# A change to a kernel

A Trainium2 kernel in raw Bass. Each change is traced through the code before it is run; then its result is given, and at the end why.

## The inputs

From the reference program:

~~~python
kernel_name = 'mk_perceiver_d1_seqx_r4_e59c96'
~~~

The reference program's inputs, by name, type and shape:

~~~text
x: float32 [2, 256, 256]
ctx_1024: float32 [2, 4096, 256]
itok_BxS_0_255: int32 [2, 256]
L0_xattn_Wqkv: float32 [4, 768, 256]
L0_xattn_bqkv: float32 [4, 768]
L0_xattn_Wo: float32 [4, 256, 256]
L0_xattn_bo: float32 [4, 256]
L0_xattn_Wq_c: float32 [4, 256, 256]
L0_xattn_Wkv_c: float32 [4, 512, 256]
L0_xattn_Wo_c: float32 [4, 256, 256]
L0_xattn_Wg: float32 [4, 1024, 256]
L0_xattn_Wu: float32 [4, 1024, 256]
L0_xattn_Wd: float32 [4, 256, 1024]
L0_xattn_n1: float32 [4, 256]
L0_xattn_n2: float32 [4, 256]
L0_xattn_n3: float32 [4, 256]
L0_xattn_nf: float32 [256]
L0_attn_wq: float32 [256, 256]
L0_attn_wkv: float32 [512, 256]
L0_attn_wo: float32 [256, 256]
L0_attn_gamma: float32 [256]
L0_attn_beta: float32 [256]
L0_ffn_w_gate: float32 [1024, 256]
L0_ffn_w_up: float32 [1024, 256]
L0_ffn_w_down: float32 [256, 1024]
~~~

## The kernel

This version passes the check below. Parts that the changes do not touch are left out, as marked.

~~~python
import math
from contextlib import ExitStack
import concourse.bass as bass
from concourse import mybir
F32 = mybir.dt.float32
F32R = mybir.dt.float32r
BF16 = mybir.dt.bfloat16
I32 = mybir.dt.int32
ALU = mybir.AluOpType
ACT = mybir.ActivationFunctionType
AX_X = mybir.AxisListType.X
P = 128
B, L, D = 2, 256, 256
H, HD = 16, 16
NL = 4
S_CTX = 4096
LOOKBACK = 128
F = 1024
QT = L // P
KT = D // P
HT = H // KT
FT = F // P
NBLK = S_CTX // P
RMS_EPS, LN_EPS = 1e-6, 1e-5
NEG = -1e30
NO_MAX = 3e38
MAGIC = 12582912.0
# ... lines 28 to 30 left out
WC_G, WC_U, WC_D, WC_N = 0, KT * F, 2 * KT * F, 2 * KT * F + FT * D
C_ID, C_CAUSAL, C_PAR, C_COS, C_SIN, C_IOTA, C_BAND = 0, 128, 256, 258, 290, 322, 450
C_HALF = 450 + QT * 128
# ... lines 34 to 36 left out
SG_H = 4
STRIP = 32
# ... lines 39 to 41 left out
RING = 3
ABS_CHUNKS = 4
NORMS = 3
GRP = [(q, r) for q in range(QT) for r in range(SG_H)]
# ... lines 46 to 51 stand in the diff
        return False, b, min(j, 1), (range(4), range(2), range(2, 4))[j]
    return True, (r - SELF_ROUNDS) // 2, None, range(2) if r % 2 == 0 else range(2, 4)
def cross_head(s, a):
    return 8 * (s % 2) + 2 * a + s // 2
def max_row(s):
    return (HD if s // 2 == 0 else 0) + s % 2
HIDDEN = [(b, f) for b in range(B) for f in range(FT)]
HIDDEN_BESIDE = [(0, 0), (1, FT - 1)]
HIDDEN_QUAD = [u for u in HIDDEN if u not in HIDDEN_BESIDE]
def perceiver(nc, x_in, ctx_in, seg_in, wa_in, wb_in, wc_in, nrm_in, bias_in, vec_in, wt_in, wf_in, const_in, out):
    stack = ExitStack()
    with stack:
        def sb(name, shape, dt=F32):
            return stack.enter_context(nc.sbuf_tensor(name, shape, dt))
        def ps(name, n):
            return stack.enter_context(nc.psum_tensor(name, [P, n], F32))
        def sem(name):
            return stack.enter_context(nc.semaphore(name))
        X0 = sb("X0", [P, 4, D])
        XE = sb("XE", [P, 4, D + 2])
        HE = sb("HE", [P, 4, D + 2])
        X, hs = XE[:, :, 0:D], HE[:, :, 0:D]
# ... lines 74 to 78 left out
        bias = sb("bias", [P, 4 * D])
        vec = bias[:, 0:3 * D]
        WT = WAB[:, 0:KT * 4 * D]
# ... lines 82 to 86 left out
        identB = sb("identB", [P, P], BF16)
        causB = sb("causB", [P, P], BF16)
# ... lines 89 to 109 left out
        XQ = [QO[:, b, :] for b in range(B)]
# ... lines 111 to 116 left out
        oT = [sb(f"oT{b}", [P, KT, L]) for b in range(B)]
# ... lines 118 to 143 left out
        bst = sb("bst", [P, 8, QT, 6])
        mv = sb("mv", [P, 8, QT, 2])
        lve = sb("lve", [P, 8, QT])
        lrs = sb("lrs", [P, 8, QT])
        ones = sb("ones", [P, P])
# ... lines 149 to 155 stand in the diff
        xq = XQ[0].bitcast(BF16).rearrange("p (t n) -> p t n", t=4)
        xqT = [XQ[1][:, b * 256:(b + 1) * 256].bitcast(BF16).rearrange("p (k n) -> p k n", k=KT) for b in range(B)]
        am = sb("am", [P, 4, 4])
        am2 = sb("am2", [P, 4, 4])
        sgu = sb("sgu", [P, 4, 3])
# ... lines 161 to 165 left out
        c_ld, seg_ld, vec_ld = sem("c_ld"), sem("seg_ld"), sem("vec_ld")
        x_ld = [sem(f"x_ld{b}") for b in range(B)]
        wa_ld, wb_ld, wc_ld, nrm_ld, bias_ld = sem("wa_ld"), sem("wb_ld"), sem("wc_ld"), sem("nrm_ld"), sem("bias_ld")
        wt_ld, wf_ld, ct_ld, g_ct_ld = sem("wt_ld"), sem("wf_ld"), sem("ct_ld"), sem("g_ct_ld")
        d_full = [sem(f"d_full{i}") for i in range(DBANKS)]
        d_free = [sem(f"d_free{i}") for i in range(DBANKS)]
        consts_set, pads_set, nb_set, seg_set = sem("consts_set"), sem("pads_set"), sem("nb_set"), sem("seg_set")
        ss_set, ms_set, rstd_set, h_set, x_set, x_kept = ([sem(f"{n}{b}") for b in range(B)] for n in ("ss_set", "ms_set", "rstd_set", "h_set", "x_set", "x_kept"))
        cos_set, sin_set, qr_set, xbo_set = ([sem(f"{n}{b}") for b in range(B)] for n in ("cos_set", "sin_set", "qr_set", "xbo_set"))
        s_full, s_max, t_full, t_exp, causal_set, rl_set = (
            sem(n) for n in ("s_full", "s_max", "t_full", "t_exp", "causal_set", "rl_set"))
        mask_cmp, mask_set = sem("mask_cmp"), sem("mask_set")
        wh_set, wl_set, hh_set, hx_set = (sem(n) for n in ("wh_set", "wl_set", "hh_set", "hx_set"))
        g_rel, g_cmp, g_mask, g_kv_full, g_kv_set, g_kt_full, g_kt_set = (
            sem(n) for n in ("g_rel", "g_cmp", "g_mask", "g_kv_full", "g_kv_set", "g_kt_full", "g_kt_set"))
        g_init, g_s_full, g_bmax, g_max, g_exp, g_t_full, g_t_copied, g_pv_done = (
            sem(n) for n in ("g_init", "g_s_full", "g_bmax", "g_max", "g_exp", "g_t_full", "g_t_copied", "g_pv_done"))
        g_dm, g_nmr, g_al, g_lr, g_lsum, g_scaled, g_added, g_rl, g_out = (
            sem(n) for n in ("g_dm", "g_nmr", "g_al", "g_lr", "g_lsum", "g_scaled", "g_added", "g_rl", "g_out"))
        sg_set, gu_full, hid_set = sem("sg_set"), sem("gu_full"), sem("hid_set")
        ln_var, ln_rstd, an_set, xn_set, beta_set, xq_set = ([sem(f"{n}{b}") for b in range(B)] for n in
            ("ln_var", "ln_rstd", "an_set", "xn_set", "beta_set", "xq_set"))
        x_part = [sem(f"x_part{b}") for b in range(B)]
        v_step, key_sin_set = sem("v_step"), sem("key_sin_set")
        qe_set = [sem(f"qe_set{b}") for b in range(B)]
        ws_full, sig_set, wpv_done, vz_set, band_set = sem("ws_full"), sem("sig_set"), sem("wpv_done"), sem("vz_set"), sem("band_set")
        qg_full, qg_free, qu_full, qu_free = sem("qg_full"), sem("qg_free"), sem("qu_full"), sem("qu_free")
        gq_scale_set, gq_scaled = sem("gq_scale_set"), sem("gq_scaled")
# ... lines 194 to 199 stand in the diff
        half = const[:, C_HALF:C_HALF + 2]
        row = const[:, C_ROW:C_ROW + 4]
        cos = const[:, C_COS:C_COS + QT * HD].rearrange("p (t d) -> p t d", t=QT)
        sin = const[:, C_SIN:C_SIN + QT * HD].rearrange("p (t d) -> p t d", t=QT)
# ... lines 204 to 210 left out
        Wd = WC[:, WC_D:WC_N].rearrange("p (k n) -> p k n", k=FT)
        Wt = WT.rearrange("p (w k n) -> p w k n", w=4, k=KT)
# ... lines 213 to 218 left out
        def next_bank(l, use):
            uses[l, use] = len(uses)
        def bank(l, use):
            return psD[uses[l, use] % DBANKS]
        def full(l, use):
            return d_full[uses[l, use] % DBANKS]
        def free(l, use):
            return d_free[uses[l, use] % DBANKS]
        def filled(l, use):
            return full(l, use), uses[l, use] // DBANKS + 1
        def free_for(l, use):
            return free(l, use), uses[l, use] // DBANKS + 1
        def emptied(l, use):
            return free(l, use), uses[l, use] // DBANKS + 2
# ... lines 233 to 246 left out
        def block_of(b, t, w, s):
            at = ((t * 2 + w) * H + SG_H * s) * STRIP
            return QKRF[b][:, at:at + P]
        def GU(t):
            return AQ[t // 2][:, (t % 2) * 2048:(t % 2) * 2048 + F]
        def GR(t):
            return AQ[t // 2][:, (t % 2) * 2048 + F:(t % 2) * 2048 + 2 * F]
        def GQ(t):
            return AT[t // 2][:, :, :].rearrange("p f n -> p (f n)").bitcast(BF16)[:, (t % 2) * 2048:(t % 2) * 2048 + F]
        def GQT(t):
            return AT[t // 2][:, :, :].rearrange("p f n -> p (f n)").bitcast(BF16)[:, (t % 2) * 2048 + F:(t % 2) * 2048 + 2 * F]
        block = stack.enter_context(nc.Block())
        @block.tensor
        def _(pe):
# ... lines 261 to 321 left out
            def scores(l, r):
# ... lines 323 to 350 left out
                for n, s in enumerate(ss):
                    for q in range(QT) if cross else (t,):
                        at, keys = ((2 * n + q) * P, P) if cross else (n * (t + 1) * P, (t + 1) * P)
# ... lines 354 to 370 left out
            def scores_T(l, r):
# ... lines 372 to 385 left out
                else:
                    for n, s in enumerate(ss):
                        for k in range(t + 1):
                            at = (n * (t + 1) + k) * P
# ... lines 390 to 393 left out
            def pv(l, r):
# ... lines 395 to 403 left out
                pe.wait_ge(*free_for(l, use))
# ... lines 405 to 410 left out
                else:
                    for k in range(t + 1):
                        for n, s in enumerate(ss):
                            at = (n * (t + 1) + k) * P
                            for a in range(4):
                                mm = pe.matmul(bank(l, use)[rows(a), n * P:(n + 1) * P], VA[b][:, k, SG_H * s + a, :],
                                               T[:, a, at:at + P], start=(at == 0), stop=True, skip_group_check=True)
                mm.then_inc(full(l, use), 1)
            def outputs_T(l, r):
# ... lines 420 to 422 left out
                next_bank(l, use)
                pe.wait_ge(*free_for(l, use))
                blocks = [2 * n + q for q in range(QT) for n in range(2)] if cross else range(len(ss))
                for n, m in enumerate(blocks):
                    mm = pe.transpose(bank(l, use)[:, n * P:(n + 1) * P], OA[:, m * P:(m + 1) * P], ident)
                mm.then_inc(full(l, use), 1)
# ... lines 429 to 431 left out
            def out_proj(l, b, use, W, source):
                next_bank(l, use)
                pe.wait_ge(*emptied(l, source))
                pe.wait_ge(*free_for(l, use))
# ... lines 436 to 441 stand in the diff
                use = f"qc{b}"
                next_bank(l, use)
                pe.wait_ge(*free_for(l, use))
                for m in range(KT):
                    mm = project(l, use, m * L, lambda k: Wqc[:, k, m * P:(m + 1) * P], lambda k: hT[b][:, k, :])
                mm.then_inc(full(l, use), 1)
            def cross_kv(l, b):
# ... lines 449 to 451 left out
                next_bank(l, use)
                pe.wait_ge(*free_for(l, use))
                project(l, use, 0, lambda k: CT[:, k, b, :], lambda k: Wkv[:, k, D:2 * D]).then_inc(full(l, use), 1)
            def cross_kT(l, b):
# ... lines 456 to 458 left out
                next_bank(l, use)
                pe.wait_ge(*free_for(l, use))
                for m in range(KT):
                    mm = project(l, use, m * P, lambda k: Wkv[:, k, m * P:(m + 1) * P], lambda k: CT[:, k, b, :], P)
                mm.then_inc(full(l, use), 1)
            def pick(i):
                return identB[:, rows(i)]
            def causal_strips():
                pe.wait_ge(consts_set, 1)
                next_bank(0, "mc")
                pe.wait_ge(*free_for(0, "mc"))
# ... lines 470 to 473 left out
                mm.then_inc(full(0, "mc"), 1)
            def query_mask_strips(i):
# ... lines 476 to 478 left out
                pe.wait_ge(*free_for(0, use))
# ... lines 480 to 482 left out
                mm.then_inc(full(0, use), 1)
# ... lines 484 to 503 left out
            def all_blocks(l, b):
                before = list(uses)[-DBANKS:]
                read = quad_reads(range(4))
                with pe.Fori(0, nb) as j:
# ... lines 508 to 524 left out
                    for i in range(NGRP + 2):
                        if i < NGRP:
# ... lines 527 to 530 left out
                            pe.matmul(S.rearrange("p (s k) -> p s k", s=4), identB[:, :],
                                      maskG[:, q, :].unsqueeze(1).broadcast_to([P, 4, P]), start=True, stop=False,
                                      skip_group_check=True)
                            for s in range(4):
                                mm = pe.matmul(S[:, s * P:(s + 1) * P], QKT[b][rows(r), s, q * P:(q + 1) * P],
                                               QKT[b][rows(r), s, L:L + P], start=False, stop=True,
                                               skip_group_check=True)
# ... lines 538 to 558 left out
            def gate_up(l, b, f):
# ... lines 560 to 563 left out
                if (b, f) in HIDDEN_BESIDE:
                    next_bank(l, f"gu{b}{f}")
                    pe.wait_ge(*free_for(l, f"gu{b}{f}"))
                    done = full(l, f"gu{b}{f}")
                else:
                    m = quad_hidden(l, b, f)
                    quad_free(hid_set, m + 1, [m % 4])
                    done = gu_full
# ... lines 572 to 637 left out
            def window_pv(b, r):
                use, n = f"pw{b}", b * WROUNDS + r
                if r == 0:
                    next_bank(NL, use)
                    pe.wait_ge(*free_for(NL, use))
# ... lines 643 to 646 left out
                for k in range(KT):
                    for e in range(2):
                        for q0, q1, _, j in WINDOW[r]:
                            at = (2 * k + e) * P + q0 % P
                            for a in range(4):
                                mm = pe.matmul(bank(NL, use)[rows(a), k * L + q0:k * L + q1],
                                               VP[b][:, j, e, k * P + a * STRIP:k * P + (a + 1) * STRIP],
                                               T[:, a, at:at + q1 - q0], start=(r == k == e == 0), stop=True,
                                               skip_group_check=True)
                mm.then_inc(wpv_done if r == 0 else full(NL, use), 1)
            def rounded_T(b):
                use = f"fn{b}"
                next_bank(NL, use)
                pe.wait_ge(xq_set[b], 2)
                pe.wait_ge(*free_for(NL, use))
                for k in range(KT):
                    for t in range(QT):
                        mm = pe.transpose(bank(NL, use)[:, :].bitcast(BF16)[:, k * L + t * P:k * L + (t + 1) * P],
                                          xq[:, 2 * b + t, k * P:(k + 1) * P], identB[:, :])
                mm.then_inc(full(NL, use), 1)
            def quantised_gate_up(t, j):
# ... lines 668 to 670 left out
                for w, ready in enumerate((qg_full, qu_full)):
                    Wx = WQ[w].rearrange("p (k n) -> p k n", k=KT)
                    for k in range(KT):
                        mm = pe.matmul(QB[j][w], xqT[t // 2][:, k, (t % 2) * P:(t % 2 + 1) * P],
                                       Wx[:, k, j * 512:(j + 1) * 512], start=(k == 0), stop=(k == KT - 1))
                    mm.then_inc(ready, 1)
            def hidden_T(t):
                next_bank(NL, f"gT{t}")
                pe.wait_ge(gq_set, t + 1)
                pe.wait_ge(*free_for(NL, f"gT{t}"))
                for f in range(FT):
# ... lines 682 to 695 stand in the diff
                pe.wait_ge(asum_set, 3 * ABS_CHUNKS)
                pe.wait_ge(pool_set, 1)
                pe.wait_ge(*free_for(NL, "sum"))
                pe.matmul(bank(NL, "sum")[:, 0:3 * ABS_CHUNKS], ones[:, :], asum[:, :], start=True, stop=True)\
                  .then_inc(full(NL, "sum"), 1)
            def layer(l, further):
# ... lines 702 to 708 left out
                out_proj(l, 0, "wo0", Wo, "oT0")
# ... lines 710 to 889 left out
            def rest(further):
# ... lines 891 to 1044 left out
                down(NL - 1, 1, range(4, FT))
# ... lines 1046 to 1056 left out
                window_pv(0, 1)
                window_scores(1, 0)
                out_proj(NL, 0, "mwo0", Wt[:, 3, :, :], "pw0")
                window_scores(1, 1)
# ... lines 1061 to 1067 stand in the diff
                quantised_gate_up(1, 0)
                quantised_gate_up(1, 1)
# ... lines 1070 to 1083 stand in the diff
            with pe.If(nb < 1):
                rest(False)
            with pe.Else():
                uses.clear()
# ... lines 1088 to 1091 left out
        def _(sp):
            for b in range(B):
                sp.dma_start(X0[:, 2 * b:2 * b + 2, :], x_in[:, 2 * b:2 * b + 2, :]).then_inc(x_ld[b], 16)
# ... lines 1095 to 1097 left out
            sp.dma_start(bias[:, :], bias_in[0:1, :].broadcast_to([P, 4 * D])).then_inc(bias_ld, 16)
# ... lines 1099 to 1103 left out
            sp.wait_ge(*filled(0, "mq3"))
            sp.wait_ge(*filled(0, "mk3"))
# ... lines 1106 to 1113 left out
            for l in range(NL - 1):
# ... lines 1115 to 1118 left out
                sp.dma_start(bias[:, :], bias_in[l + 1:l + 2, :].broadcast_to([P, 4 * D])).then_inc(bias_ld, 16)
                sp.wait_ge(*filled(l, "wo1"))
# ... lines 1121 to 1123 left out
                sp.wait_ge(*filled(l, "cwo1"))
# ... lines 1125 to 1127 left out
                sp.wait_ge(*filled(l, "y1"))
# ... lines 1129 to 1143 left out
        def _(act):
            def squares(l, i, b):
                for t in range(QT):
# ... lines 1147 to 1150 left out
                    a = nc.scalar.activation(HE[:, 2 * b + t, 0:D + 1], XE[:, 2 * b + t, 0:D + 1], ACT.Square,
                                             scale=1.0 / math.sqrt(D), accum_out=ms[:, i * B + b, t:t + 1])
# ... lines 1153 to 1158 left out
            def key_strips(l, b):
                use = f"tk{b}"
                act.wait_ge(*filled(l, use))
                for s in range(4):
                    m = s % 2
                    a = nc.scalar.activation(QKT[b][:, s, L:L + P], bank(l, use)[:, m * P:(m + 1) * P], ACT.Identity,
                                             scale=half[:, s // 2:s // 2 + 1], bias=row[:, s:s + 1])
# ... lines 1166 to 1236 left out
            def band_strips(r):
                use = f"mw{r}"
                act.wait_ge(*filled(NL, use))
                nc.scalar.activation(maskQ[:, r, :], bank(NL, use)[:, :], ACT.Copy).then_inc(free(NL, use), 1)
# ... lines 1241 to 1244 left out
            def sum_abs(n):
                if n == 0:
                    act.wait_ge(wf_ld, 16)
                    act.wait_ge(hid_set, (NL - 1) * len(HIDDEN_QUAD))
                    act.wait_ge(*emptied(NL - 2, f"gu1{FT - 1}"))
                else:
                    act.wait_ge(asum_set, n)
                w, at = n // ABS_CHUNKS, n % ABS_CHUNKS * 512
                nc.scalar.activation(SG[:, :, :].rearrange("p a n -> p (a n)"), WF[:, w, at:at + 512],
                                     ACT.Abs, accum_out=asum[:, n:n + 1]).then_inc(asum_set, 1)
            def window_q(b):
                act.wait_ge(*filled(NL, f"wq{b}"))
# ... lines 1257 to 1259 left out
                a.then_inc(free(NL, f"wq{b}"), 1)
            def window_v(b):
                act.wait_ge(vz_set, 1)
                act.wait_ge(*filled(NL, f"wv{b}"))
                for e in range(2):
                    at = slice(e * HD, (e + 1) * HD)
                    a = nc.scalar.activation(VP[b][:, 0:2, e, :].rearrange("p j (g c) -> p j g c", c=STRIP)[:, :, :, at],
                                             bank(NL, f"wv{b}")[:, :].rearrange("p (j g c) -> p j g c", j=2, c=STRIP)[:, :, :, at],
                                             ACT.Copy)
                a.then_inc(free(NL, f"wv{b}"), 1)
            def sigmoid_table():
                nc.scalar.activation(warm[:, :], mhalf[:, 0:1], ACT.Sigmoid)
            def sigmoids(n):
# ... lines 1273 to 1275 left out
                elif n == 3:
                    act.wait_ge(*filled(NL, "pw0"))
                nc.scalar.activation(PTR[:, n % 2, :], QD[:, :], ACT.Sigmoid).then_inc(sig_set, 1)
            def ternary(n):
                w, at, size = (n, 0, 2048) if n < 2 else (2, (n - 2) * 1024, 1024)
                act.wait_ge(tern_step, w + 1)
                if n == 0:
                    act.wait_ge(*filled(NL - 1, "cwo1"))
                if n == 2:
                    act.wait_ge(wl_set, NL * B * FT)
# ... lines 1286 to 1297 stand in the diff
                self_strips(l, 1, 1, 0)
                strip_outputs(l, 2)
                copy_oT(l, 0, "oT0")
                query_max_strips(l, 3)
# ... lines 1302 to 1439 left out
            def rest(further):
# ... lines 1441 to 1596 left out
                ternary(1)
# ... lines 1598 to 1600 left out
                sigmoids(3)
                window_v(1)
                ternary(2)
                copy_oT(NL, 1, "pw1")
# ... lines 1605 to 1621 stand in the diff
                rest(True)
        @block.vector
        def _(dve):
            steps = [0]
            def done(ins):
                steps[0] += 1
                ins.then_inc(v_step, 1)
                dve.wait_ge(v_step, steps[0])
            def first_mean_square(b):
                dve.wait_ge(ln_var[b], 1)
                done(dve.reciprocal(ms[:, b, :], lve[:, b, :]))
                done(dve.tensor_tensor(ms[:, b, :], ms[:, b, :], mv[:, b, :, 1], ALU.mult))
                dve.tensor_scalar(ms[:, b, :], ms[:, b, :], RMS_EPS, None, ALU.add).then_inc(ms_set[b], 1)
            def normalise(l, i, b):
                dve.wait_ge(rstd_set[b], l * NORMS + i + 1)
                for t in range(QT):
                    dve.tensor_scalar(hs[:, 2 * b + t, :], X[:, 2 * b + t, :], rstd[:, i * B + b, t:t + 1], None,
                                      ALU.mult).then_inc(h_set[b], 1)
            def weigh_T(l, i, b):
                use = f"n{i}{b}"
                dve.wait_ge(nrm_ld, l * 16 + 16)
                dve.wait_ge(*filled(l, use))
                for k in range(KT):
                    v = dve.tensor_scalar(hT[b][:, k, :], bank(l, use)[:, k * L:(k + 1) * L],
                                          nrm[:, i * KT + k:i * KT + k + 1], None, ALU.mult)
                v.then_inc(free(l, use), 1)
            def biased_qk(l, b, t):
# ... lines 1649 to 1651 left out
                dve.wait_ge(*filled(l, use))
                dve.scalar_tensor_tensor(QK[b][:, t, :], bank(l, use)[:, :], (rstd if l else rs0)[:, b, t:t + 1], bias[:, 0:2 * D], ALU.mult, ALU.add)\
                   .then_inc(free(l, use), 1)
            def biased_v(l, b):
# ... lines 1656 to 1658 left out
                dve.wait_ge(*filled(l, use))
# ... lines 1660 to 1663 left out
                v.then_inc(free(l, use), 1)
# ... lines 1665 to 1670 left out
            def key_sines(b, t):
                half = HD // 2
# ... lines 1673 to 1687 left out
            def maxima(l, r):
# ... lines 1689 to 1691 left out
                if cross:
                    at = max_row(ss[0])
# ... lines 1694 to 1802 left out
            def layernorm_stats(n, b, src):
                if n < B:
                    dve.wait_ge(x_ld[b], 16)
                for t in range(QT):
                    v = dve.bn_stats(bst[:, n, t, :], src[:, 2 * b + t, :])
                done(v)
                for t in range(QT):
                    v = dve.bn_aggr(mv[:, n, t, :], bst[:, n, t, :])
                done(v)
                dve.tensor_scalar(lve[:, n, :], mv[:, n, :, 1], LN_EPS, None, ALU.add).then_inc(ln_var[b], 1)
            def layernorm_apply(n, b, src, dst, last):
                dve.wait_ge(ln_rstd[b], n // B + 1)
                for t in range(QT):
                    v = dve.tensor_scalar(dst[:, 2 * b + t, :], src[:, 2 * b + t, :], mv[:, n, t, 0:1],
                                          lrs[:, n, t:t + 1], ALU.subtract, ALU.mult)
                last(v)
            def centre(b):
                for t in range(QT):
                    v = dve.tensor_scalar(hs[:, 2 * b + t, :], X0[:, 2 * b + t, :], mv[:, b, t, 0:1], None, ALU.subtract)
                v.then_inc(x_set[b], 1)
            def first_scale(b):
                dve.wait_ge(ln_rstd[b], 1)
# ... lines 1825 to 1829 left out
            def quantise_scales(t, n, src, which):
                a = (am, am2)[which]
                done(dve.tensor_reduce(a[:, t:t + n, 0], src, AX_X, ALU.max, apply_absolute_value=True))
                done(dve.tensor_scalar(a[:, t:t + n, 3], a[:, t:t + n, 0], 1e-5, 1.0 / 127.0, ALU.max, ALU.mult))
                done(dve.reciprocal(a[:, t:t + n, 2], a[:, t:t + n, 3]))
            def add_layers(b):
# ... lines 1836 to 1840 left out
                done(v)
            def window_T(b):
                dve.wait_ge(*filled(NL, f"an{b}"))
                dve.tensor_copy(hT[b][:, :, :].rearrange("p k n -> p (k n)"), bank(NL, f"an{b}")[:, :])\
                   .then_inc(free(NL, f"an{b}"), 1)
            def window_k(b):
                dve.wait_ge(*filled(NL, f"wk{b}"))
                dve.tensor_copy(kTs[b][:, :, :].rearrange("p k n -> p (k n)"), bank(NL, f"wk{b}")[:, :])\
                   .then_inc(free(NL, f"wk{b}"), 1)
            def window_middle_v(b):
                dve.wait_ge(vz_set, 1)
                dve.wait_ge(*filled(NL, f"wm{b}"))
                for e in range(2):
                    at = slice(e * HD, (e + 1) * HD)
                    v = dve.tensor_copy(VP[b][:, 2, e, :].rearrange("p (g c) -> p g c", c=STRIP)[:, :, at],
                                        bank(NL, f"wm{b}")[:, 0:D].rearrange("p (g c) -> p g c", c=STRIP)[:, :, at])
                v.then_inc(free(NL, f"wm{b}"), 1)
            def window_sum(b):
                use = f"mwo{b}"
                dve.wait_ge(*filled(NL, use))
                dve.tensor_tensor(X[:, 2 * b:2 * b + 2, :], hs[:, 2 * b:2 * b + 2, :], tiles(bank(NL, use)[:, :]), ALU.add)\
                   .then_inc(free(NL, use), 1)
                dve.wait_ge(*emptied(NL, use))
            def window_gamma(b):
                for t in range(QT):
# ... lines 1866 to 1871 stand in the diff
                for t in range(QT):
                    v = dve.scalar_tensor_tensor(X0[:, 2 * b + t, :], hs[:, 2 * b + t, :], lrs[:, 4 + b, t:t + 1],
                                                 X0[:, 2 * b + t, :], ALU.mult, ALU.add)
                done(v)
            def round_tokens(b):
                ts = (2 * b, 2 * b + 1)
                quantise_scales(b * 2, 2, hs[:, 2 * b:2 * b + 2, :], 0)
                for t in ts:
                    v = dve.tensor_scalar(hs[:, t, :], hs[:, t, :], am[:, t, 2:3], MAGIC, ALU.mult, ALU.add)
# ... lines 1881 to 1895 stand in the diff
                                         sgu[:, t, 1:2], GR(t)[:, j * 512:(j + 1) * 512], ALU.mult, ALU.mult)\
# ... lines 1897 to 1913 stand in the diff
            def means():
                dve.wait_ge(*filled(NL, "sum"))
                dve.tensor_reduce(awsum[:, :], bank(NL, "sum")[:, 0:3 * ABS_CHUNKS].rearrange("p (w c) -> p w c", w=3), AX_X,
# ... lines 1917 to 1922 stand in the diff
                dve.tensor_copy(bandB[:, :, :], band).then_inc(band_set, 1)
                dve.wait_ge(mask_cmp, 1)
                dve.tensor_tensor(maskB[:, :, :], mA0, mB0, ALU.add).then_inc(mask_set, 1)
            def layer(l, further):
# ... lines 1927 to 2090 left out
            def rest(further):
# ... lines 2092 to 2253 left out
                layernorm_stats(2, 0, X0)
# ... lines 2255 to 2257 left out
                layernorm_apply(2, 0, X0, hs, lambda v: v.then_inc(an_set[0], 1))
# ... lines 2259 to 2264 left out
                layernorm_stats(3, 1, X0)
                layernorm_apply(3, 1, X0, hs, lambda v: v.then_inc(an_set[1], 1))
# ... lines 2267 to 2270 left out
                window_sum(0)
                layernorm_stats(4, 0, X)
                window_gamma(0)
                window_residual(0)
# ... lines 2275 to 2310 stand in the diff
            steps_so_far = steps[0]
            with dve.If(nb < 1):
                rest(False)
            with dve.Else():
                steps[0] = steps_so_far
                rest(True)
        @block.gpsimd
        def _(pool):
# ... lines 2319 to 2324 stand in the diff
            pool.wait_ge(pool_set, 1)
            def rsqrt(l, i, b):
                if l == i == 0:
                    pool.wait_ge(ms_set[b], 1)
# ... lines 2329 to 2332 left out
            def ln_rsqrt(n):
                pool.wait_ge(ln_var[n % B], n // B + 1)
                nc.gpsimd.tensor_tensor(lrs[:, n, :], lve[:, n, :], mhalf[:, :], ALU.pow).then_inc(ln_rstd[n % B], 1)
# ... lines 2336 to 2345 left out
            def sines(l, b, t):
                half = HD // 2
# ... lines 2348 to 2355 left out
            def add_bo(l, b):
                if l == 0:
                    pool.wait_ge(x_kept[b], 1)
                else:
                    pool.wait_ge(*filled(l, f"n0{b}"))
                    pool.wait_ge(ss_set[b], l * NORMS)
                pool.wait_ge(bias_ld, l * 16 + 16)
                x = X[:, 2 * b:2 * b + 2, :]
                nc.gpsimd.tensor_tensor(x, x, bias[:, 3 * D:4 * D].unsqueeze(1).broadcast_to([P, QT, D]), ALU.add)\
# ... lines 2365 to 2371 left out
            def weigh_last(b):
                pool.wait_ge(vec_ld, 16)
                pool.wait_ge(*emptied(NL - 1, f"y{b}"))
                nc.gpsimd.tensor_tensor(On[b][:, :, :], X[:, 2 * b:2 * b + 2, :], vec[:, 0:D].unsqueeze(1).broadcast_to([P, QT, D]),
                                        ALU.mult).then_inc(xn_set[b], 1)
            def add_beta(b):
                pool.wait_ge(an_set[b], 1)
# ... lines 2379 to 2389 stand in the diff
                    pool.wait_ge(mw_set, 1)
                nc.gpsimd.tensor_scalar(WF[:, w, :], WF[:, w, :], rw[:, w:w + 1], MAGIC, ALU.mult, ALU.add).then_inc(tern_step, 1)
            def all_blocks(l, b):
                pool.wait_ge(*emptied(l, "ot7" if b == 0 else "ot9"))
                nc.gpsimd.tensor_tensor(segR[:, :], segF[:, :], ones[:, 0:4], ALU.mult).then_inc(g_rel, 1)
                pool.wait_ge(g_rel, 2 * (l * B + b) * (nb + 1) + 1)
                nc.gpsimd.tensor_tensor(segL[:, :], segR[:, :], look[:, :], ALU.subtract).then_inc(g_rel, 1)
# ... lines 2397 to 2399 left out
                with pool.Fori(0, nb) as j:
# ... lines 2401 to 2403 left out
                    nc.gpsimd.tensor_tensor(segR[:, :], segR[:, :], step[:, :], ALU.subtract).then_inc(g_rel, 1)
                    nc.gpsimd.tensor_tensor(segL[:, :], segL[:, :], step[:, :], ALU.subtract).then_inc(g_rel, 1)
                    pool.wait_ge(g_max, (c + 1) * NGRP)
                    nc.gpsimd.tensor_tensor(dm[:, :], nmN[:, :], nmR[:, :], ALU.subtract).then_inc(g_dm, 1)
                    pool.wait_ge(g_dm, c + 1)
                    nc.gpsimd.tensor_tensor(nmR[:, :], nmN[:, :], ones[:, 0:QT * H], ALU.mult).then_inc(g_nmr, 1)
                    pool.wait_ge(g_al, c + 1)
                    nc.gpsimd.tensor_tensor(lR[:, :], lR[:, :], al[:, :], ALU.mult).then_inc(g_lr, 1)
                    pool.wait_ge(g_lr, c + 1)
                    pool.wait_ge(g_exp, (c + 1) * NGRP)
                    nc.gpsimd.tensor_tensor(lR[:, :], lR[:, :], lB[:, :], ALU.add).then_inc(g_lsum, 1)
# ... lines 2415 to 2459 left out
            def rest(further):
# ... lines 2461 to 2504 left out
                rsqrt(NL, 0, 1)
                ln_rsqrt(3)
                add_beta(1)
                ln_rsqrt(4)
# ... lines 2509 to 2514 stand in the diff
                rest(True)
def constants():
    import numpy as np
    c = np.zeros((P, C_N), np.float32)
# ... lines 2519 to 2533 left out
    for r, parts in enumerate(WINDOW):
        for q0, q1, k0, _ in parts:
            back = np.arange(q0, q1)[None, :] - (k0 + p[:, None])
            at = C_BAND + r * P + q0 % P
            c[:, at:at + q1 - q0] = np.where((back >= 1) & (back <= HD), 0.0, NEG)
# ... lines 2539 to 2545 left out
def kernel(**inputs):
# ... lines 2547 to 2550 left out
    X, A, G = "L0_xattn_", "L0_attn_", "L0_ffn_"
# ... lines 2552 to 2559 left out
    bias = np.concatenate([a[X + "bqkv"], a[X + "bo"]], -1)
    vec = np.concatenate([a[X + "nf"], a[A + "gamma"], a[A + "beta"]])[None, :]
# ... lines 2562 to 2573 left out
~~~

## The check

Each version is built for the chip and then run in the instruction-level simulator with its race detector on. The run must end, and the outputs must be finite and agree with the reference within bounds. A version can fail by a data race, a semaphore race, a deadlock, NaN or inf, wrong values, a read of memory that it has not written, or a refusal by the build. The simulator fills memory that was never written with NaN and refuses most reads of bytes that still belong to an earlier tile.

## Change 1, to the kernel above

~~~diff
--- before.py
+++ after.py
@@ -46,6 +46,7 @@
 NGRP = len(GRP)
 WINDOW = [[(0, 128, 0, 0)], [(128, 144, 64, 2), (144, 256, 128, 1)]]
 WROUNDS = len(WINDOW)
+LAST = 3
 def round_of(r):
     if r < SELF_ROUNDS:
         b, j = r // 3, r % 3
@@ -149,7 +150,10 @@
         asum = sb("asum", [P, 3 * ABS_CHUNKS])
         awsum = sb("awsum", [P, 3])
         negmagic = sb("negmagic", [P, 1])
+        c127 = sb("c127", [P, 1])
         mw = sb("mw", [P, 3])
+        nmw = sb("nmw", [P, 1])
+        minus = causB
         rw = sb("rw", [P, 3])
         WQ = ([WAB[:, (2 + w) * 1024:(3 + w) * 1024].bitcast(BF16) for w in range(2)]
               + [WC[:, 0:1024].bitcast(BF16)])
@@ -194,6 +198,8 @@
         asum_set, mw_set, tern_set, sgu_set = sem("asum_set"), sem("mw_set"), sem("tern_set"), sem("sgu_set")
         pool_set, tern_step = sem("pool_set"), sem("tern_step")
         gq_set = sem("gq_set")
+        cen_set, tok_scale_set, tok_scaled, hidden_sgu_set = sem("cen_set"), sem("tok_scale_set"), sem("tok_scaled"), sem("hidden_sgu_set")
+        last_scaled, last_set, minus_set = sem("last_scaled"), sem("last_set"), sem("minus_set")
         stored = sem("stored")
         ident = const[:, C_ID:C_ID + P]
         parity = const[:, C_PAR:C_PAR + 2]
@@ -436,6 +442,20 @@
                 for t in range(QT):
                     mm = project(l, use, t * D, lambda k: oT[b][:, k, t * P:(t + 1) * P], lambda k: W[:, k, :])
                 mm.then_inc(full(l, use), 1)
+            def out_proj_on_tokens(b, source):
+                use = f"mwo{b}"
+                next_bank(NL, use)
+                pe.wait_ge(an_set[b], 1)
+                pe.wait_ge(*free_for(NL, use))
+                for t in range(QT):
+                    pe.matmul(bank(NL, use)[:, t * D:(t + 1) * D], ident, hs[:, 2 * b + t, :], start=(t == 0), stop=False,
+                              skip_group_check=True)
+                pe.wait_ge(*emptied(NL, source))
+                for t in range(QT):
+                    for k in range(KT):
+                        mm = pe.matmul(bank(NL, use)[:, t * D:(t + 1) * D], oT[b][:, k, t * P:(t + 1) * P], Wt[:, 3, k, :],
+                                       start=False, stop=(k == KT - 1), skip_group_check=True)
+                mm.then_inc(full(NL, use), 1)
             def cross_q(l, b):
                 pe.wait_ge(*emptied(l, f"n1{b}"))
                 pe.wait_ge(wb_ld, l * 16 + 16)
@@ -682,14 +702,29 @@
                     mm = pe.transpose(bank(NL, f"gT{t}")[:, :].bitcast(BF16)[:, f * P:(f + 1) * P],
                                       GQ(t)[:, f * P:(f + 1) * P], identB[:, :])
                 mm.then_inc(full(NL, f"gT{t}"), 1)
+            def last_hidden_T(half):
+                use = f"gT{LAST}{half}"
+                next_bank(NL, use)
+                pe.wait_ge(last_set, half + 1)
+                pe.wait_ge(*free_for(NL, use))
+                for n in range(FT // 2):
+                    at = half * F // 2 + n * P
+                    mm = pe.transpose(bank(NL, use)[:, :].bitcast(BF16)[:, n * P:(n + 1) * P], GQ(LAST)[:, at:at + P], identB[:, :])
+                mm.then_inc(full(NL, use), 1)
             def quantised_down(t):
                 next_bank(NL, f"d{t}")
                 pe.wait_ge(tern_set, 4)
-                pe.wait_ge(*emptied(NL, f"gT{t}"))
                 pe.wait_ge(*free_for(NL, f"d{t}"))
+                if t < LAST:
+                    pe.wait_ge(minus_set, 1)
+                    for f in range(FT):
+                        pe.matmul(bank(NL, f"d{t}")[:, 0:D], minus[:, :], WQ[2][:, f * D:(f + 1) * D], start=(f == 0), stop=False)
+                    pe.wait_ge(*emptied(NL, f"gT{t}"))
                 for f in range(FT):
+                    if t == LAST and f % (FT // 2) == 0:
+                        pe.wait_ge(*emptied(NL, f"gT{LAST}{f // (FT // 2)}"))
                     mm = pe.matmul(bank(NL, f"d{t}")[:, 0:D], GQT(t)[:, f * P:(f + 1) * P],
-                                   WQ[2][:, f * D:(f + 1) * D], start=(f == 0), stop=(f == FT - 1))
+                                   WQ[2][:, f * D:(f + 1) * D], start=(t == LAST and f == 0), stop=(f == FT - 1))
                 mm.then_inc(full(NL, f"d{t}"), 1)
             def sums():
                 next_bank(NL, "sum")
@@ -1061,7 +1096,7 @@
                 window_v(1)
                 window_pv(1, 0)
                 window_pv(1, 1)
-                out_proj(NL, 1, "mwo1", Wt[:, 3, :, :], "pw1")
+                out_proj_on_tokens(1, "pw1")
                 rounded_T(0)
                 quantised_gate_up(0, 0)
                 quantised_gate_up(0, 1)
@@ -1070,14 +1105,15 @@
                 rounded_T(1)
                 quantised_gate_up(2, 0)
                 quantised_gate_up(2, 1)
+                hidden_T(0)
                 quantised_gate_up(3, 0)
                 quantised_gate_up(3, 1)
-                hidden_T(0)
                 hidden_T(1)
                 quantised_down(0)
                 hidden_T(2)
+                last_hidden_T(0)
+                last_hidden_T(1)
                 quantised_down(1)
-                hidden_T(3)
                 quantised_down(2)
                 quantised_down(3)
             uses_so_far, quad_so_far = dict(uses), list(quad_use)
@@ -1286,12 +1322,31 @@
                 nc.scalar.activation(WQ[w][:, at:at + size], WF[:, w, at:at + size], ACT.Sign, bias=negmagic[:, :])\
                   .then_inc(tern_set, 1)
             def quantised_gates(t, j):
-                act.wait_ge(sgu_set, t // 2 * 2 + 2)
+                act.wait_ge(sgu_set, t // 2 + 1)
                 act.wait_ge(qg_full, 2 * t + j + 1)
                 nc.scalar.activation(GR(t)[:, j * 512:(j + 1) * 512], QB[j][0], ACT.Silu, scale=sgu[:, t, 0:1]).then_inc(qg_free, 1)
             def scale_hidden(t):
                 act.wait_ge(gq_scale_set, t + 1)
                 nc.scalar.activation(GU(t), GU(t), ACT.Copy, scale=am2[:, t, 2:3], bias=MAGIC).then_inc(gq_scaled, 1)
+            def scale_last_hidden():
+                act.wait_ge(gq_scale_set, LAST + 1)
+                nc.scalar.activation(GU(LAST)[:, F // 2:F], GU(LAST)[:, F // 2:F], ACT.Copy, scale=am2[:, LAST, 2:3], bias=MAGIC)\
+                  .then_inc(last_scaled, 1)
+            def hidden_T(t):
+                act.wait_ge(*filled(NL, f"gT{t}"))
+                nc.scalar.activation(GQT(t), bank(NL, f"gT{t}")[:, :].bitcast(BF16), ACT.Relu, scale=-1.0, bias=c127[:, :])\
+                  .then_inc(free(NL, f"gT{t}"), 1)
+            def centre(b):
+                act.wait_ge(ln_var[b], 4)
+                for t in range(QT):
+                    a = nc.scalar.activation(hs[:, 2 * b + t, :], X0[:, 2 * b + t, :], ACT.Identity, scale=-1.0,
+                                             bias=mv[:, 6 + b, t, 0:1])
+                a.then_inc(cen_set, 1)
+            def scale_tokens(b):
+                act.wait_ge(tok_scale_set, 1)
+                for t in range(QT):
+                    a = nc.scalar.activation(hs[:, 2 * b + t, :], hs[:, 2 * b + t, :], ACT.Copy, scale=am[:, 2 * b + t, 1:2], bias=MAGIC)
+                a.then_inc(tok_scaled, 1)
             def layer(l, further):
                 self_strips(l, 1, 0, 1)
                 strip_outputs(l, 1)
@@ -1605,17 +1660,22 @@
                 silu_table()
                 quantised_gates(0, 0)
                 quantised_gates(0, 1)
+                centre(1)
                 quantised_gates(1, 0)
+                scale_tokens(1)
                 quantised_gates(1, 1)
+                scale_hidden(0)
+                ternary(3)
                 quantised_gates(2, 0)
                 quantised_gates(2, 1)
+                scale_hidden(1)
                 quantised_gates(3, 0)
-                scale_hidden(0)
-                ternary(3)
-                scale_hidden(1)
+                hidden_T(0)
                 quantised_gates(3, 1)
                 scale_hidden(2)
-                scale_hidden(3)
+                hidden_T(1)
+                scale_last_hidden()
+                hidden_T(2)
             with act.If(nb < 1):
                 rest(False)
             with act.Else():
@@ -1866,6 +1926,23 @@
                     v = dve.scalar_tensor_tensor(hs[:, 2 * b + t, :], X[:, 2 * b + t, :], mv[:, 4 + b, t, 0:1],
                                                  vec[:, D:2 * D], ALU.subtract, ALU.mult)
                 done(v)
+            def window_sum_stats(b):
+                use, n = f"mwo{b}", 4 + b
+                dve.wait_ge(*filled(NL, use))
+                for t in range(QT):
+                    v = dve.bn_stats(bst[:, n, t, :], bank(NL, use)[:, t * D:(t + 1) * D])
+                done(v)
+                for t in range(QT):
+                    v = dve.bn_aggr(mv[:, n, t, :], bst[:, n, t, :])
+                done(v)
+                dve.tensor_scalar(lve[:, n, :], mv[:, n, :, 1], LN_EPS, None, ALU.add).then_inc(ln_var[b], 1)
+            def window_sum_gamma(b):
+                use = f"mwo{b}"
+                for t in range(QT):
+                    v = dve.scalar_tensor_tensor(hs[:, 2 * b + t, :], bank(NL, use)[:, t * D:(t + 1) * D], mv[:, 4 + b, t, 0:1],
+                                                 vec[:, D:2 * D], ALU.subtract, ALU.mult)
+                v.then_inc(free(NL, use), 1)
+                dve.wait_ge(*emptied(NL, use))
             def window_residual(b):
                 dve.wait_ge(beta_set[b], 1)
                 dve.wait_ge(ln_rstd[b], 3)
@@ -1881,15 +1958,30 @@
                 done(v)
                 for t in ts:
                     dve.tensor_scalar(xq[:, t, :], hs[:, t, :], MAGIC, 127.0, ALU.subtract, ALU.min).then_inc(xq_set[b], 1)
-                for w in range(2):
-                    dve.tensor_scalar(sgu[:, 2 * b:2 * b + 2, w], am[:, 2 * b:2 * b + 2, 3], mw[:, w:w + 1], None, ALU.mult)\
-                       .then_inc(sgu_set, 1)
+                token_sgu(b)
+            def token_sgu(b):
+                dve.tensor_tensor(sgu[:, 2 * b:2 * b + 2, 0:2], am[:, 2 * b:2 * b + 2, 3].unsqueeze(2).broadcast_to([P, 2, 2]),
+                                  mw[:, 0:2].unsqueeze(1).broadcast_to([P, 2, 2]), ALU.mult).then_inc(sgu_set, 1)
+            def centred_scales(b):
+                ts = slice(2 * b, 2 * b + 2)
+                dve.wait_ge(cen_set, 1)
+                done(dve.tensor_reduce(am[:, ts, 0], hs[:, ts, :], AX_X, ALU.max, apply_absolute_value=True))
+                dve.wait_ge(ln_rstd[b], 4)
+                done(dve.tensor_tensor(am[:, ts, 0], am[:, ts, 0], lrs[:, 6 + b, :], ALU.mult))
+                done(dve.tensor_scalar(am[:, ts, 3], am[:, ts, 0], 1e-5, 1.0 / 127.0, ALU.max, ALU.mult))
+                done(dve.reciprocal(am[:, ts, 2], am[:, ts, 3]))
+                dve.scalar_tensor_tensor(am[:, ts, 1], am[:, ts, 2], -1.0, lrs[:, 6 + b, :], ALU.mult, ALU.mult).then_inc(tok_scale_set, 1)
+                token_sgu(b)
+            def round_centred(b):
+                dve.wait_ge(tok_scaled, 1)
+                for t in (2 * b, 2 * b + 1):
+                    dve.tensor_scalar(xq[:, t, :], hs[:, t, :], MAGIC, 127.0, ALU.subtract, ALU.min).then_inc(xq_set[b], 1)
             def rounded_T(b):
                 dve.wait_ge(*filled(NL, f"fn{b}"))
                 dve.tensor_scalar(xqT[b][:, :, :].rearrange("p k n -> p (k n)"), bank(NL, f"fn{b}")[:, :].bitcast(BF16)[:, 0:KT * L],
                                   -128.0, None, ALU.max).then_inc(free(NL, f"fn{b}"), 1)
             def quantised_hidden(t, j):
-                dve.wait_ge(sgu_set, t // 2 * 2 + 2)
+                dve.wait_ge(sgu_set, t // 2 + 1)
                 dve.wait_ge(qu_full, 2 * t + j + 1)
                 dve.wait_ge(qg_free, 2 * t + j + 1)
                 dve.scalar_tensor_tensor(GU(t)[:, j * 512:(j + 1) * 512], QB[j][1],
@@ -1897,17 +1989,28 @@
                    .then_inc(qu_free, 1)
             def hidden_scales(t):
                 dve.wait_ge(qu_free, 2 * t + 2)
-                quantise_scales(t, 1, GU(t).unsqueeze(1), 1)
-                dve.tensor_scalar(sgu[:, t, 2:3], am2[:, t, 3:4], mw[:, 2:3], None, ALU.mult).then_inc(gq_scale_set, 1)
+                done(dve.tensor_reduce(am2[:, t:t + 1, 0], GU(t).unsqueeze(1), AX_X, ALU.max, apply_absolute_value=True))
+                done(dve.tensor_scalar(am2[:, t:t + 1, 3], am2[:, t:t + 1, 0], 1e-5, 1.0 / 127.0, ALU.max, ALU.mult))
+                dve.reciprocal(am2[:, t:t + 1, 2], am2[:, t:t + 1, 3]).then_inc(gq_scale_set, 1)
             def round_hidden(t):
                 dve.wait_ge(gq_scaled, t + 1)
-                dve.tensor_scalar(GQ(t), GU(t), MAGIC, 127.0, ALU.subtract, ALU.min).then_inc(gq_set, 1)
-            def hidden_T(t):
-                dve.wait_ge(*filled(NL, f"gT{t}"))
-                dve.tensor_scalar(GQT(t), bank(NL, f"gT{t}")[:, :].bitcast(BF16), -128.0, None, ALU.max)\
-                   .then_inc(free(NL, f"gT{t}"), 1)
+                dve.tensor_scalar(GQ(t), GU(t), MAGIC, -128.0, ALU.subtract, ALU.max).then_inc(gq_set, 1)
+            def scale_last_hidden():
+                dve.wait_ge(gq_scale_set, LAST + 1)
+                done(dve.tensor_scalar(GU(LAST)[:, 0:F // 2], GU(LAST)[:, 0:F // 2], am2[:, LAST, 2:3], MAGIC, ALU.mult, ALU.add))
+            def round_last_hidden(half):
+                if half:
+                    dve.wait_ge(last_scaled, 1)
+                at = slice(half * F // 2, (half + 1) * F // 2)
+                dve.tensor_scalar(GQ(LAST)[:, at], GU(LAST)[:, at], MAGIC, 127.0, ALU.subtract, ALU.min).then_inc(last_set, 1)
+            def last_hidden_T(half):
+                use = f"gT{LAST}{half}"
+                dve.wait_ge(*filled(NL, use))
+                at = slice(half * F // 2, (half + 1) * F // 2)
+                dve.tensor_scalar(GQT(LAST)[:, at], bank(NL, use)[:, :].bitcast(BF16)[:, 0:F // 2], -128.0, None, ALU.max)\
+                   .then_inc(free(NL, use), 1)
             def output(t):
-                dve.wait_ge(gq_scale_set, t + 1)
+                dve.wait_ge(hidden_sgu_set, t + 1)
                 dve.wait_ge(*filled(NL, f"d{t}"))
                 dve.scalar_tensor_tensor(X[:, t, :], bank(NL, f"d{t}")[:, 0:D], sgu[:, t, 2:3], X0[:, t, :],
                                          ALU.mult, ALU.add).then_inc(free(NL, f"d{t}"), 1)
@@ -1917,6 +2020,7 @@
                                   ALU.add).then_inc(free(NL, "sum"), 1)
                 dve.wait_ge(*emptied(NL, "sum"))
                 done(dve.tensor_scalar(mw[:, :], awsum[:, :], 1.0 / (F * D), 1e-5, ALU.mult, ALU.max))
+                dve.tensor_scalar(nmw[:, :], mw[:, 2:3], -1.0, None, ALU.mult)
                 dve.reciprocal(rw[:, :], mw[:, :]).then_inc(mw_set, 1)
             def masks():
                 compare(0, 4, segL, segF, mA0, mB0).then_inc(mask_cmp, 1)
@@ -2275,36 +2379,35 @@
                 layernorm_stats(6, 0, X0)
                 layernorm_apply(6, 0, X0, hs, done)
                 round_tokens(0)
-                window_sum(1)
-                layernorm_stats(5, 1, X)
+                window_sum_stats(1)
                 rounded_T(0)
-                window_gamma(1)
+                window_sum_gamma(1)
                 window_residual(1)
                 layernorm_stats(7, 1, X0)
                 quantised_hidden(0, 0)
                 quantised_hidden(0, 1)
-                layernorm_apply(7, 1, X0, hs, done)
-                round_tokens(1)
+                centred_scales(1)
+                hidden_scales(0)
+                round_centred(1)
                 quantised_hidden(1, 0)
+                rounded_T(1)
                 quantised_hidden(1, 1)
-                rounded_T(1)
-                hidden_scales(0)
+                hidden_scales(1)
+                round_hidden(0)
                 quantised_hidden(2, 0)
-                hidden_scales(1)
                 quantised_hidden(2, 1)
+                hidden_scales(2)
+                round_hidden(1)
                 quantised_hidden(3, 0)
-                hidden_scales(2)
-                round_hidden(0)
-                round_hidden(1)
                 quantised_hidden(3, 1)
-                hidden_T(0)
                 hidden_scales(3)
+                scale_last_hidden()
+                round_last_hidden(0)
                 round_hidden(2)
-                hidden_T(1)
+                round_last_hidden(1)
                 output(0)
-                round_hidden(3)
-                hidden_T(2)
-                hidden_T(3)
+                last_hidden_T(0)
+                last_hidden_T(1)
                 output(1)
                 output(2)
                 output(3)
@@ -2319,6 +2422,7 @@
             pool.memset(mhalf[:, :], -0.5)
             pool.memset(XE[:, :, D:D + 1], math.sqrt(RMS_EPS * D))
             pool.memset(negmagic[:, :], -MAGIC)
+            pool.memset(c127[:, :], 127.0)
             pool.memset(step[:, :], float(P))
             pool.memset(look[:, :], float(LOOKBACK))
             pool.memset(ones[:, :], 1.0).then_inc(pool_set, 1)
@@ -2379,11 +2483,16 @@
                 x = X0[:, 2 * b:2 * b + 2, :]
                 nc.gpsimd.tensor_tensor(x, x, vec[:, 2 * D:3 * D].unsqueeze(1).broadcast_to([P, QT, D]), ALU.add)\
                     .then_inc(beta_set[b], 1)
+            def hidden_sgu(t):
+                pool.wait_ge(gq_scale_set, t + 1)
+                nc.gpsimd.tensor_tensor(sgu[:, t, 2:3], am2[:, t, 3:4], nmw[:, :] if t < LAST else mw[:, 2:3], ALU.mult)\
+                    .then_inc(hidden_sgu_set, 1)
             def value_pads():
                 pool.wait_ge(*filled(NL - 1, "cwo1"))
                 for b in range(B):
                     g = pool.memset(VPF[b], 0.0)
                 g.then_inc(vz_set, 1)
+                pool.memset(minus[:, :], -127.0).then_inc(minus_set, 1)
             def scale_ternary(w):
                 if w == 0:
                     pool.wait_ge(wf_ld, 16)
@@ -2509,6 +2618,8 @@
                 ln_rsqrt(6)
                 ln_rsqrt(5)
                 ln_rsqrt(7)
+                for t in range(4):
+                    hidden_sgu(t)
             with pool.If(nb < 1):
                 rest(False)
             with pool.Else():
~~~

### Trace

1. The hunks in order.
 - `LAST = 3`. New SBUF `c127`, `nmw`, each [P,1] fp32; `minus` is a second name for `causB` [P,P] bf16.
 - Seven semaphores.
 - PE `out_proj_on_tokens`: bank `mwo1`, reads `hs`, `oT[1]`, `Wt`.
 - PE `last_hidden_T`: banks `gT30`, `gT31`; `quantised_down` gains eight `minus` matmuls for t<3.
 - PE order: `hidden_T(0)` earlier, `hidden_T(3)` replaced.
 - ACT: `sgu_set` wait counts, `hidden_T`, `centre`, `scale_tokens`, `scale_last_hidden`, new order.
 - DVE: `window_sum_stats`, `window_sum_gamma`, `token_sgu`, `centred_scales`, `round_centred`, changed hidden scales and rounding, `nmw`, new order.
 - Pool: `c127` and `minus` memsets, four `hidden_sgu`.

2. `out_proj_on_tokens(1)`. It waits `an_set[1]` 1, which `layernorm_apply(3, 1, X0, hs, ...)` gives on its last write. The t=0 identity matmul has `start=True`, columns 0:256; the t=1 one has `start=False`, columns 256:512. Is t=1 added to stale data? The Trainium skill's PSUM page states that `first_mm` clears the bits of the whole 2 KiB bank on the quadrants written, so t=1 finds clear bits and overwrites. The four weight matmuls then add. Result: hs + oT·Wt, which is what `window_sum` formed. `oT` is ready through `emptied(NL, "pw1")`, the wait of the old `out_proj`.

3. `window_sum_stats(1)` reads the bank after `filled`. Each instruction has one PSUM input, with `vec` in SBUF. n=5: `ln_var[1]` goes to 3, as before. `window_sum_gamma` overwrites `hs[:, 2:4]`; PE's read of `hs` lies before the `mwo1` increment, and TensorE matmuls complete in program order, so that is ordered. The free increment sits on the last write and `dve.wait_ge(*emptied(NL, use))` makes it visible before `window_residual`. `X` is no longer written here; residual uses `hs` and `X0`, not `X`.

4. Tokens of b=1. ACT `centre(1)` waits `ln_var[1]` 4: n=1, 3, 5, 7 give exactly four. `X0` and `mv[:, 7]` were closed by `done` before that. It writes mean − x. DVE waits `cen_set` 1, takes the absolute maximum, multiplies by `lrs[:, 7, :]` after `ln_rstd[1]` 4 (Pool's `ln_rsqrt(7)`). Then `am[..., 1]` = −(1/scale)·lrs, so ACT's product is (x − mean)·lrs/scale: the two signs cancel. Column 1 of `am` is used by no other printed line. `tok_scale_set` sits on the writer of column 1; `tok_scaled` on the second of two ACT writes, and the ScalarE queue is strict FIFO. `round_centred` raises `xq_set[1]` twice, matching PE's wait of 2.

5. `token_sgu`: [P,2,2] output, both inputs broadcast to [P,2,2]; value am[t]·mw[w], as the two old instructions. Increments are now 1 and 2. Waits are `t // 2 + 1`: t=0,1 need 1, t=2,3 need 2. Both readers were changed alike, so no count is stale.

6. The inverted hidden rows, t<3. `round_hidden` gives max(q, −128) in bf16; ACT gives Relu(127 − q) = 127 − min(q,127), from 0 to 255, integers that bf16's eight significant bits hold. The `minus` matmuls give −127·ΣW, since every lhsT entry is −127. Adding Σ(127 − q)W leaves −ΣqW. Pool sets `sgu[:, t, 2]` to am2·`nmw` = −am2·mw, so the sign returns. For t=3 both clips are ordinary (min on rounding, max after transpose), and the scale is `mw[:, 2:3]`. Magnitudes stay near 260 thousand at most, exact in fp32.

7. Does `start` fit? For t<3 the first `minus` matmul has `start=(f == 0)`, and the second loop's start is `t == LAST and f == 0`, false; for t=3 it is true at f=0. Each group has one start and one stop.

8. Who writes the new operands? `c127` is memset before the `ones` memset that raises `pool_set`; Pool waits on that before producing `tern_step`, which ACT's `ternary` awaits long before `hidden_T(0)`. `nmw` is written after `done` on `mw`, one instruction before the `mw_set` reciprocal. Pool reads it after `gq_scale_set`, from a much later DVE instruction with many `done` waits between. `sgu[:, t, 2]` is written by Pool and read by `output(t)` after `hidden_sgu_set` t+1; DVE writes only columns 0:2, other bytes.

9. `minus` over `causB`: does an old reader remain? Pool writes after `value_pads` has waited `filled(NL - 1, "cwo1")`. PE reads of the causal mask issued before that projection are complete. Lines with the individual reads are left out, but self-attention of the last layer precedes `cwo1`. PE's read follows `minus_set` 1.

10. Half rows of t=3. DVE scales columns 0:512, ACT 512:1024, both after `gq_scale_set` 4, when the maximum has been read. DVE closes its own write with `done`; the second half is rounded after `last_scaled` 1. `last_set` 1 and 2 match `half + 1`. The transposes use 512 bf16 columns of a bank; `quantised_down(3)` waits on each half at f=0 and f=4.

11. Deadlock, early part. DVE `round_centred` needs `scale_tokens`, behind ACT `quantised_gates(1, 0)`, which needs PE (1,0); that needs only (0,·) consumed and weights. DVE `rounded_T(1)` stands before `quantised_hidden(1, 1)`: PE `rounded_T(1)` is behind (1,1), whose `QB[1]` was freed by (0,1). It goes through. `round_hidden(0)` needs ACT `scale_hidden(0)`, behind gates (1,1): present.

12. Late part. PE `hidden_T(0)` needs `gq_set` 1, issued by DVE before `quantised_hidden(2, 0)`. DVE (3,0) needs PE (3,0) after `hidden_T(0)`: no cycle. ACT `hidden_T(0)` between gates (3,0) and (3,1) needs only that transpose. `round_hidden(1)` needs `gq_scaled` 2, behind gates (2,1) only. PE `quantised_down(0)` needs ACT `hidden_T(0)`. DVE `round_last_hidden(1)` needs ACT `scale_last_hidden`, behind ACT `hidden_T(1)`, whose transpose needs `gq_set` 2, already given. `output(0)` precedes `last_hidden_T(0)` on DVE, but PE `quantised_down(0)` precedes both halves.

13. Bank ring. `DBANKS` is left out. The tail is gT0, gT1, d0, gT2, gT30, gT31, d1, d2, d3. With four banks, gT30 needs gT0, gT31 needs gT1, d1 needs d0 (`output(0)`), d2 needs gT2, d3 needs gT30. With two, gT30 needs d0, still available. Every release stands ahead of its waiter. ACT and DVE increments on one free semaphore are separated by PE's `free_for`. `mwo1` is held longer, but only `fn0` has to be filled before DVE releases it.

14. Overwrites: `GQT(t)` for t<3 now comes from ACT after PE filled the transpose bank, so the `GQ` reads are over, and the two regions are disjoint halves. `gq_scaled` and `gq_set` run to 3 and are awaited to 3. Operands: no Pool instruction touches PSUM, PSUM outputs of bf16 are transposes only, and the [P,1] pointer scalars are fp32.

15. No fault was met. The riskiest access is the Pool write of −127 into the aliased mask, closed by `filled(NL - 1, "cwo1")` and `minus_set`. The remaining doubt is in left-out lines: other `causB` readers and the waits in `quantised_gate_up`. The forecast is a pass.

Verdict before the run: it passes the check (chance of passing: 85 in 100).

### Result

The version passed the check.

## Why change 1 passed

A near version failed with a data race:

~~~text
PsumBankConflict: PSUM bank conflict (core 0): DVE READ(psD0) and the earlier PE WRITE(psD0) both use PSUM bank 4, partitions 0-31, and nothing orders them: the earlier instruction is PE instruction #4519 and engine DVE is only synchronized with PE instructions through #4515.
Prior Instruction I-5796 :  PE Matmult out=[dt.bfloat16@psD0_set+896:[[1024, 128], [1, 128]]] in=[dt.bfloat16@identB_set:[[128, 128], [1, 128]], dt.bfloat16@HID1_set+2944:[[4096, 128], [1, 128]]] start_tensor_calc=True stop_tensor_calc=True is_transpose=True tile_size=(128, 128) tile_position=(0, 0)  update:S[d_full0]++1
[cut]
~~~

From that version to this one (the hunks that bear on the fault; 2 others are left out):

~~~diff
--- before.py
+++ after.py
@@ -697,15 +697,19 @@
             def hidden_T(t):
                 next_bank(NL, f"gT{t}")
+                pe.wait_ge(gq_set, t + 1)
                 pe.wait_ge(*free_for(NL, f"gT{t}"))
-                if t < LAST:
-                    pe.wait_ge(gq_set, t + 1)
                 for f in range(FT):
-                    if t == LAST and f % (FT // 2) == 0:
-                        pe.wait_ge(last_set, f // (FT // 2) + 1)
                     mm = pe.transpose(bank(NL, f"gT{t}")[:, :].bitcast(BF16)[:, f * P:(f + 1) * P],
                                       GQ(t)[:, f * P:(f + 1) * P], identB[:, :])
-                    if t == LAST and f == FT // 2 - 1:
-                        mm.then_inc(last_T, 1)
                 mm.then_inc(full(NL, f"gT{t}"), 1)
+            def last_hidden_T(half):
+                use = f"gT{LAST}{half}"
+                next_bank(NL, use)
+                pe.wait_ge(last_set, half + 1)
+                pe.wait_ge(*free_for(NL, use))
+                for n in range(FT // 2):
+                    at = half * F // 2 + n * P
+                    mm = pe.transpose(bank(NL, use)[:, :].bitcast(BF16)[:, n * P:(n + 1) * P], GQ(LAST)[:, at:at + P], identB[:, :])
+                mm.then_inc(full(NL, use), 1)
             def quantised_down(t):
                 next_bank(NL, f"d{t}")
@@ -1110,5 +1112,6 @@
                 quantised_down(0)
                 hidden_T(2)
-                hidden_T(3)
+                last_hidden_T(0)
+                last_hidden_T(1)
                 quantised_down(1)
                 quantised_down(2)
@@ -2002,9 +2005,9 @@
                 dve.tensor_scalar(GQ(LAST)[:, at], GU(LAST)[:, at], MAGIC, 127.0, ALU.subtract, ALU.min).then_inc(last_set, 1)
             def last_hidden_T(half):
-                use = f"gT{LAST}"
-                dve.wait_ge(*(filled(NL, use) if half else (last_T, 1)))
+                use = f"gT{LAST}{half}"
+                dve.wait_ge(*filled(NL, use))
                 at = slice(half * F // 2, (half + 1) * F // 2)
-                dve.tensor_scalar(GQT(LAST)[:, at], bank(NL, use)[:, :].bitcast(BF16)[:, at], -128.0, None, ALU.max)\
-                   .then_inc(*((free(NL, use), 1) if half else (last_bounded, 1)))
+                dve.tensor_scalar(GQT(LAST)[:, at], bank(NL, use)[:, :].bitcast(BF16)[:, 0:F // 2], -128.0, None, ALU.max)\
+                   .then_inc(free(NL, use), 1)
             def output(t):
                 dve.wait_ge(hidden_sgu_set, t + 1)
~~~

The easiest place to break is the split transpose of `LAST`: DVE bounds the first half while PE may still be transposing the second. `last_hidden_T` makes this safe with `use = f"gT{LAST}{half}"` and one `next_bank(NL, use)` per half. DVE then reads a half only after `filled(NL, use)`, whose increment sits on that half's last transpose.

The near version put all eight transposes in one bank, `gT3`. It signalled `last_T` at `f == FT // 2 - 1`, and DVE read the first half on that signal. The message shows this. The earlier PE instruction, #4519, writes `psD0_set+896`, which is f=7 (7·128=896), and carries the `d_full0` increment. DVE was synchronized only through #4515, four earlier, which is f=3. The DVE instruction is not printed; it is likely the half-0 `tensor_scalar` in `last_hidden_T`.

The columns are disjoint, yet the bank is shared. The deciding rule is in the message (bank 4, partitions 0-31, nothing orders them) and in the Trainium skill's PSUM page: guard by bank × quadrant, not by address. Consecutive uses get different banks through `uses[l, use] % DBANKS`, given at least two banks; the value of `DBANKS` is not printed.

On a chip. No chip run of this version is shown, and a pass in the simulator leaves that open.

The trace in hindsight. The forecast was right. Step 13 comes nearest to the deciding point: it gives `gT30` and `gT31` separate ring places, and the order gT0, gT1, d0, gT2, gT30, gT31, d1, d2, d3 recounts correctly. It uses this only against deadlock. Step 10 checks `last_set` and the 512 columns, but never asks whether PE writes one half's bank while DVE reads the other half. Step 15 names the `minus` alias as riskiest instead. Step 13 assumed ring sizes of two and four because `DBANKS` is left out. Step 9 rested on unprinted `causB` reads. The pass settles both doubts for the path that the simulated run executed.

To carry over. When a PSUM result is split so that one engine reads the first part while TensorE writes the second, check that the parts lie in different banks, or at least in different quadrants; disjoint columns of one bank do not separate them.
